# A change to a kernel

A Trainium2 kernel in raw Bass. Each change is traced through the code before it is run; then its result is given, and at the end why.

## The inputs

From the reference program:

~~~python
kernel_name = 'mk_seq_preln_d1_jaxref_r4_85e362'
_drawn_inputs = setup_inputs
def setup_inputs(seed: int=0):
    np.random.seed(seed)
    _w = jnp.asarray
    def _L0_attn_setup():
        import jax, jax.numpy as jnp
        import numpy as np
        B, S, D, H = (2, 512, 256, 16)
        HD = D // H
        key = jax.random.key(seed)
        ks = jax.random.split(key, 5)
        return {'x': jax.random.normal(ks[0], (B, S, D), dtype=jnp.float32), 'qkv_w': jax.random.normal(ks[1], (3 * D, D), dtype=jnp.float32) * (1.0 / np.sqrt(D)), 'qkv_b': jax.random.normal(ks[2], (3 * D,), dtype=jnp.float32) * 0.02, 'proj_w': jax.random.normal(ks[3], (D, D), dtype=jnp.float32) * (1.0 / np.sqrt(D)), 'proj_b': jax.random.normal(ks[4], (D,), dtype=jnp.float32) * 0.02}
    _L0_attn_in = _L0_attn_setup()
    def _L0_ffn_setup():
        import jax, jax.numpy as jnp
        import numpy as np
        FP8_MAX = 448.0
        key = jax.random.key(seed)
        k_x, k_w, k_b = jax.random.split(key, 3)
        B, S, IN, OUT = (4, 2048, 256, 256)
        x = jax.random.normal(k_x, (B, S, IN), dtype=jnp.float32)
        w_fp32 = jax.random.normal(k_w, (OUT, IN), dtype=jnp.float32)
        weight_fp8 = w_fp32.astype(jnp.float8_e4m3fn).astype(jnp.float32)
        bias = jax.random.normal(k_b, (OUT,), dtype=jnp.float32)
        input_scale = jnp.ones((1,), dtype=jnp.float32)
        weight_scale = jnp.ones((1,), dtype=jnp.float32)
        return {'x': x, 'weight_fp8': weight_fp8, 'bias': bias, 'input_scale': input_scale, 'weight_scale': weight_scale}
    _L0_ffn_in = _L0_ffn_setup()
    _d = {'L0_attn_x': _L0_attn_in['x'], 'L0_attn_qkv_w': _L0_attn_in['qkv_w'], 'L0_attn_qkv_b': _L0_attn_in['qkv_b'], 'L0_attn_proj_w': _L0_attn_in['proj_w'], 'L0_attn_proj_b': _L0_attn_in['proj_b'], 'L0_ffn_weight_fp8': _L0_ffn_in['weight_fp8'], 'L0_ffn_bias': _L0_ffn_in['bias'], 'L0_ffn_input_scale': _L0_ffn_in['input_scale'], 'L0_ffn_weight_scale': _L0_ffn_in['weight_scale']}
    _x0 = _d['L0_attn_x']
    _d['L0_attn_x'] = jax.random.normal(jax.random.fold_in(jax.random.key(seed), 1), (16, 512, 256), dtype=_x0.dtype)
    del _x0
    return _d
def setup_inputs(seed=0):
    import zlib
    import numpy as np
    out = dict(_drawn_inputs(seed))
    spreads = {}
    factors = {}
    for name, (base, spread) in spreads.items():
        noise = np.random.default_rng([zlib.crc32(name.encode()), seed]).standard_normal(out[name].shape)
        drawn = base * np.exp(spread * noise) if base else spread * noise
        out[name] = jnp.asarray(drawn.astype(out[name].dtype))
    for name, factor in factors.items():
        out[name] = (out[name] * factor).astype(out[name].dtype)
    return out
~~~

## The kernel

This version passes the check below. Parts that the changes do not touch are left out, as marked.

~~~python
from contextlib import ExitStack
import concourse.bass as bass
from concourse import mybir
F32 = mybir.dt.float32
BF16 = mybir.dt.bfloat16
F32R = mybir.dt.float32r
U32 = mybir.dt.uint32
ALU = mybir.AluOpType
ACT = mybir.ActivationFunctionType
AX_X = mybir.AxisListType.X
P = 128
B, S, D, H = 16, 512, 256, 16
HD = D // H
SCALE = float(HD) ** -0.5
EPS = 1e-5
NJ = S // P
NC = D // P
HT = P // HD
NT = H // HT
Q_PARTS = [0, 0, 1]
K_PARTS = [0, 1, 0]
PAIRS = [(0, 0), (0, 1), (1, 0)]
KR = HD * len(Q_PARTS)
NM = 2
KM = KR + NM
HALF = P // 2
NS = HT // 2
# ... lines 28 to 30 left out
FP8_ROUND = 1.5 * 2.0 ** 20
EXPONENT = 0x7F800000
# ... lines 33 to 54 stand in the diff
    with ExitStack() as ctx:
        def sb(name, shape, dt=F32):
            return ctx.enter_context(nc.sbuf_tensor(name, shape, dt))
        def ps(name, shape):
            return ctx.enter_context(nc.psum_tensor(name, shape, F32))
        def sem(name):
            return ctx.enter_context(nc.semaphore(name))
        wqkv_p = sb("wqkv_p", [P, 2, NC, 3 * D], F32R)
        wproj_p = sb("wproj_p", [P, 2, NC, D], F32R)
# ... lines 64 to 81 left out
        xn = sb("xn", [P, NJ, D])
        xnT = sb("xnT", [P, S])
        xnT_p = sb("xnT_p", [P, 2, NC, S], F32R)
        parts = sb("parts", [P, 2 * NT, 2, S])
# ... lines 86 to 93 stand in the diff
        on = sb("on", [P, S // 32, 32])
        oT = sb("oT", [P, S])
        oT_p = sb("oT_p", [P, 2, NT, S], F32R)
        xres = sb("xres", [P, NJ, D])
        h = sb("h", [P, NJ, D])
# ... lines 99 to 114 left out
        ps_s = ps("ps_s", [P, 2, 2, S])
        ps_o = ps("ps_o", [P, S])
        ps_m = ps("ps_m", [P, S])
# ... lines 118 to 124 left out
        ones = sem("ones")
        ks_ones = sem("ks_ones")
# ... lines 127 to 133 stand in the diff
        qk_done = sem("qk_done")
        v_done = sem("v_done")
        s_done = sem("s_done")
        mt_done = sem("mt_done")
# ... lines 138 to 142 left out
        xnT_ready = sem("xnT_ready")
        oT_high = sem("oT_high")
        whole_ready = sem("whole_ready")
        v_ready = sem("v_ready")
        exp_done = sem("exp_done")
        hqT_ready = sem("hqT_ready")
# ... lines 149 to 154 left out
        max_done = sem("max_done")
        nmax_split = sem("nmax_split")
# ... lines 157 to 160 left out
        h_ready = sem("h_ready")
        pow2 = sem("pow2")
        round_c = sem("round_c")
        y_ready = sem("y_ready")
# ... lines 165 to 168 left out
        oT_low = sem("oT_low")
        high_ready = sem("high_ready")
        low_ready = sem("low_ready")
# ... lines 172 to 178 left out
        hq_ready = sem("hq_ready")
        def past(count):
# ... lines 181 to 187 stand in the diff
                    prepare()
            finish(B - 1)
        block = ctx.enter_context(nc.Block())
        @block.sync
        def _(sp):
            sp.dma_start(xin[0][:], x_d[0]).then_inc(x_in[0], 16)
            sp.dma_start(ident[:], eye).then_inc(ident_in, 16)
            sp.dma_start(b_qk[:], qk_bT).then_inc(ident_in, 16)
            sp.dma_start(wqkv, qkv_wT.rearrange("(c p) e -> p c e", p=P)).then_inc(w_in, 16)
            for dst, src in ((wproj, proj_wT.rearrange("(c p) e -> p c e", p=P)), (b_v[:], v_bT),
# ... lines 198 to 202 left out
                sp.dma_start(dst, src).then_inc(consts, 16)
            sp.wait_ge(ones, 1)
            for par in range(2):
                for t in range(NT):
                    for g in range(2):
# ... lines 208 to 214 stand in the diff
                if past(b - 1):
                    sp.wait_ge(xn_ready, b - 1)
                settled()
                sp.dma_start(xin[par][:], x_d[bass.ds(b, 1)].rearrange("a p j d -> (a p) j d")).then_inc(x_in[par], 16)
            def reload(b, par):
                if past(b):
# ... lines 221 to 307 stand in the diff
                        pe.wait_ge(wqkv_ready, 2)
                first = (n % 2) * D + (n // 2) * P
                for m, (pw, px) in enumerate(PAIRS):
                    for c in range(NC):
# ... lines 312 to 319 stand in the diff
                        for c in range(NC):
                            last = nc.tensor.matmul(ps_m[:, j * D:(j + 1) * D], xnT_p[:, px, c, tok],
# ... lines 322 to 340 stand in the diff
                        for t in range(NT):
                            last = nc.tensor.matmul(bank[:, j * D:(j + 1) * D], oT_p[:, px, t, tok],
# ... lines 343 to 367 stand in the diff
                        for part in range(2):
                            last = nc.tensor.matmul(bank[:, j * D:(j + 1) * D], hqT[:, c, tok], wlin_p[:, part, c, :],
                                                    start=(c == 0 and part == 0),
                                                    stop=(c == NC - 1 and part == 1))
                last.then_inc(lin_done, 1)
# ... lines 373 to 382 stand in the diff
                keys = slice((2 * kp + w // 2) * P, (2 * kp + w // 2 + 1) * P)
                rows = slice(HALF * g, HALF * g + KM)
                nc.tensor.matmul(ps_t[:, g, :], ks[par][rows, slot, keys], qs[par][rows, slot, :],
                                 start=True, stop=True).then_inc(st_done, 1)
            def scores(b, par, s, g, first, last):
                t, slot = s // (STEPS // 2), s // NJ
                if first:
                    if s in (0, STEPS // 2):
                        pe.wait_ge(stacked[t][par], 96 * (b - par) + 192)
                    if past(STEPS * b + s - 1):
                        pe.wait_ge(max_done, STEPS * b + s - 1)
                queries = slice(s % NJ * P, (s % NJ + 1) * P)
                rows = slice(HALF * g, HALF * g + KR)
# ... lines 396 to 399 left out
            def values(b, par, n, a):
                t, odd, kp = n // 4, n // 2 % 2, n % 2
                if a == 0:
                    if n == 0:
                        pe.wait_ge(v_ready, 2 * b + 2)
                    pe.wait_ge(exp_done, 2 * (STEPS * b + 4 * n + 4))
                    if kp == 0:
# ... lines 407 to 455 stand in the diff
                last.then_inc(bias_done, 1)
            def finish(b):
# ... lines 458 to 464 stand in the diff
                    for c in range(NC):
                        for j in range(2):
                            last = nc.tensor.transpose(psb[:, (2 * c + j) * P:(2 * c + j + 1) * P],
# ... lines 468 to 474 stand in the diff
        def _(act):
            def exps(b, s, a):
                n, w = s // 4, s % 4
                if w == 0 and a == 0 and past(UNITS * b + n - 1):
                    act.wait_ge(pv_done, UNITS * b + n - 1)
                if isinstance(b, int) and b == 0 and s == 0:
                    act.wait_ge(const_v, 9)
                act.wait_ge(st_done, 2 * (STEPS * b + s) + a + 1)
                nc.scalar.activation(pt[n % 2][:, w % 2 + 2 * a, w // 2, :], ps_t[:, a, :], ACT.Exp, scale=SCALE).then_inc(exp_done, 1)
            def copy_v(b, par, half):
                act.wait_ge(v_done, 2 * b + half + 1)
                if isinstance(b, int) and b == 0:
                    act.wait_ge(ones, 3)
                if past(UNITS * (b - 1)):
                    act.wait_ge(pv_done, UNITS * (b - 1))
                nc.scalar.copy(vt[par][:, 2 * half:2 * half + 2, :, 0:HD],
                               ps_m[:].rearrange("p (j h e) -> p j h e", j=2, h=H)).then_inc(v_ready, 1)
# ... lines 492 to 499 left out
            def copy_oT(b, t):
                act.wait_ge(oT_ready, NT * b + t + 1)
                if past(b):
                    act.wait_ge(proj_done, 2 * b)
                nc.scalar.copy(oT_p[:, 0, t, :], oT[:]).then_inc(oT_high, 1)
            def copy_qk(b, par, n):
                t, bias = n // 2, b_qk[:, (n % 2) * NT + n // 2:(n % 2) * NT + n // 2 + 1]
                bank = ps_s[:, n // 2, n % 2, :] if isinstance(b, int) and b == 0 else ps_m[:]
                act.wait_ge(qk_done, 4 * b + n + 1)
                if past(b):
                    act.wait_ge(stacked[t][1 - par], 96 * (b - 2 + par) + 192)
                if b == 0:
                    nc.scalar.activation(parts[:, n, 0, :].bitcast(F32R), bank, ACT.Identity, bias=bias)
                nc.scalar.activation(parts[:, n, 1, :], bank, ACT.Identity, bias=bias).then_inc(whole_ready, 1)
            def copy_hqT(b):
                act.wait_ge(xq_done, b + 1)
                if past(b):
                    act.wait_ge(lin_done, 2 * b)
# ... lines 518 to 538 stand in the diff
                    act.wait_ge(xq_done, b + half + 1)
                    if half == 0:
                        act.wait_ge(lin_done, 2 * b)
                    nc.scalar.copy(hqT[:, :, 2 * half * P:2 * (half + 1) * P],
                                   ps_t[:, half, :].bitcast(BF16)[:, 0:S].rearrange("p (c n) -> p c n", c=NC)
                                   ).then_inc(hqT_ready, 1)
# ... lines 545 to 549 left out
        def _(dve):
            def prepare():
# ... lines 552 to 565 left out
                dve.tensor_copy(b_v_rep, b_v[:].unsqueeze(2).to_broadcast([P, NT, P])).then_inc(const_v, 1)
                dve.tensor_copy(wproj_p[:, 0], wproj).then_inc(const_v, 1)
                dve.wait_ge(bias_done, 1)
                dve.tensor_tensor(b_proj[:], ps_m[:, 0:D], b_proj[:], ALU.add).then_inc(const_v, 1)
# ... lines 570 to 572 left out
                dve.tensor_scalar(wlin_rest, wlin, s_w[:, 0:1], None, ALU.mult).then_inc(const_v, 1)
                dve.wait_ge(const_v, 7)
                dve.tensor_copy(wlin_p[:, 0], wlin_rest).then_inc(const_v, 1)
# ... lines 576 to 586 stand in the diff
                    if past(b):
                        dve.wait_ge(xn_ready, b)
                dve.bn_stats(st1[:, j, :], xin[par][:, j, :]).then_inc(ln1_sums, 1)
            def ln1_finish(b):
                dve.wait_ge(ln1_sums, NJ * b + NJ)
                dve.sem_inc(met, 1)
                for j in range(NJ):
                    last = dve.bn_aggr(mv1[:, j, :], st1[:, j, :])
                last.then_inc(ln1_mv, 1)
# ... lines 596 to 598 left out
            def ln2_sum(b, j):
                if j == 0 and past(b):
                    dve.wait_ge(hn_ready, b)
                if j % 2 == 0:
                    dve.wait_ge(h_ready, 2 * b + j // 2 + 1)
                    dve.sem_inc(met, 1)
                dve.bn_stats(st2[:, j, :], h[:, j, :]).then_inc(ln2_sums, 1)
            def ln2_finish(b):
                dve.wait_ge(ln2_sums, NJ * b + NJ)
                dve.sem_inc(met, 1)
                for j in range(NJ):
                    last = dve.bn_aggr(mv2[:, j, :], st2[:, j, :])
                last.then_inc(ln2_mv, 1)
# ... lines 612 to 627 stand in the diff
                if past(4 * b + g):
                    dve.wait_ge(on_ready, 4 * b + g)
                dve.transpose(ot[:].rearrange("p a c -> p (a c)"), ps_o[:]).then_inc(ot_ready, 1)
            def out_reciprocal(b, g):
                dve.wait_ge(ot_ready, 4 * b + g + 1)
                dve.reciprocal(rden[:], ot[:, :, HD]).then_inc(rden_ready, 1)
            def out_back(b, t):
                dve.wait_ge(on_ready, 4 * b + 2 * t + 2)
                if past(NT * b + t):
                    dve.wait_ge(oT_low, NT * b + t)
                dve.transpose(oT[:], on[:].rearrange("p a c -> p (a c)")).then_inc(oT_ready, 1)
            def add_residual(b, half, bank=ps_m[:]):
# ... lines 640 to 647 stand in the diff
            def power_of_two(b):
                dve.wait_ge(clipped, b + 1)
                dve.tensor_scalar(cr[:].bitcast(U32), hn[:].bitcast(U32), EXPONENT, None,
                                  ALU.bitwise_and).then_inc(pow2, 1)
            def rounding_constant(b):
                dve.wait_ge(pow2, b + 1)
                dve.tensor_scalar(cr[:], cr[:], FP8_MIN_NORMAL, FP8_ROUND, ALU.max, ALU.mult).then_inc(round_c, 1)
            def finish_linear(b, half, bank=ps_m[:], halves=False):
# ... lines 656 to 658 left out
                tok = slice(2 * half, 2 * half + 2)
                dve.scalar_tensor_tensor(out=h[:, tok, :].rearrange("p j d -> p (j d)"), in0=bank,
                                         scalar=s_in[:, 0:1], in1=h[:, tok, :].rearrange("p j d -> p (j d)"),
# ... lines 662 to 706 stand in the diff
                dve.wait_ge(rden_ready, 4 * b + 4)
                dve.tensor_tensor(on[:, :, HD:2 * HD], ot[:, :, 0:HD],
                                  rden[:].unsqueeze(2).to_broadcast([P, S // 32, HD]), ALU.mult).then_inc(on_ready, 1)
                out_back(b, 1)
                dve.wait_ge(oT_high, NT * b + 2)
                dve.tensor_tensor(oT_p[:, 1, 1, :], oT[:], oT_p[:, 0, 1, :].bitcast(F32),
                                  ALU.subtract).then_inc(oT_low, 1)
# ... lines 714 to 753 left out
        def _(pool):
# ... lines 755 to 775 left out
            def low_oT(b, t):
                pool.wait_ge(oT_high, NT * b + t + 1)
                if past(b):
                    pool.wait_ge(proj_done, 2 * b)
                pool.tensor_tensor(oT_p[:, 1, t, :], oT[:], oT_p[:, 0, t, :].bitcast(F32),
                                   ALU.subtract).then_inc(oT_low, 1)
            def add_bias(b):
                pool.wait_ge(xr_in, 16 * b + 16)
                if isinstance(b, int) and b == 0:
                    pool.wait_ge(const_v, 9)
                pool.tensor_tensor(xres[:], xres[:], b_proj[:].unsqueeze(1).to_broadcast([P, NJ, D]),
                                   ALU.add).then_inc(res_ready, 1)
# ... lines 788 to 793 left out
            def out_divide(b, g):
                pool.wait_ge(rden_ready, 4 * b + g + 1)
                if g % 2 == 0 and past(NT * b + g // 2):
                    pool.wait_ge(oT_ready, NT * b + g // 2)
                half = slice(HD * (g % 2), HD * (g % 2) + HD)
                pool.tensor_tensor(on[:, :, half], ot[:, :, 0:HD], rden[:].unsqueeze(2).to_broadcast([P, S // 32, HD]),
                                   ALU.mult).then_inc(on_ready, 1)
# ... lines 801 to 815 left out
            def add_linear_bias(b):
                pool.wait_ge(hn_ready, b + 1)
                pool.tensor_tensor(h[:], h[:], b_lin[:].unsqueeze(1).to_broadcast([P, NJ, D]),
                                   ALU.add).then_inc(hb_ready, 1)
            def round_fp8(b):
                pool.wait_ge(round_c, b + 1)
                pool.tensor_tensor(hn[:], hn[:], cr[:], ALU.add).then_inc(sum_c, 1)
                pool.wait_ge(sum_c, b + 1)
                if past(b):
# ... lines 825 to 864 stand in the diff
                    tok = slice(2 * half, 2 * half + 2)
# ... lines 866 to 868 left out
                    pool.tensor_scalar(rs2[:, tok], rs2[:, tok], s_inv[:, 0:1], 0.0, ALU.mult,
                                       ALU.add).then_inc(rs2_ready, 1)
                for half in range(2):
                    tok = slice(2 * half, 2 * half + 2)
                    pool.wait_ge(hn_ready, b + half + 1)
# ... lines 874 to 880 stand in the diff
    import numpy as np
    import concourse.bacc as bacc
# ... lines 883 to 893 stand in the diff
    nc = bacc.Bacc("TRN2", target_bir_lowering=False, num_devices=1)
    arrays = {f"in_{k}": np.ascontiguousarray(v) for k, v in a.items()}
    args = [nc.dram_tensor(k, v.shape, mybir.dt.from_np(v.dtype), kind="ExternalInput").ap()
            for k, v in arrays.items()]
    out = nc.dram_tensor("out_0", (B, S, D), F32, kind="ExternalOutput").ap()
# ... lines 899 to 901 left out
~~~

## The check

Each version is built for the chip and then run in the instruction-level simulator with its race detector on. The run must end, and the outputs must be finite and agree with the reference within bounds. A version can fail by a data race, a semaphore race, a deadlock, NaN or inf, wrong values, a read of memory that it has not written, or a refusal by the build. The simulator fills memory that was never written with NaN and refuses most reads of bytes that still belong to an earlier tile. The race detector takes semaphore waits and drains, with what follows from them, as order. Queue order serves between TensorE's matmuls and transposes, except in the row-tile case below; on another engine it does not order a compute instruction's write after an earlier compute instruction's read, whatever the distance. It also counts as data races, when nothing orders them, two engines on one PSUM bank and 32-partition quadrant, reads included; two matmuls from different row tiles of one tiling mode into one bank and quadrant; and two Pool instructions in which different Q7 cores both read or both write the same 16 partitions, the cores being counted from each operand's start partition. A wait on an engine's compute instruction covers its earlier compute instructions. Most reads of SBUF or PSUM bytes last written under another tensor's name are refused, padding included.

## Change 1, to the kernel above

~~~diff
--- before.py
+++ after.py
@@ -33,22 +33,25 @@
 STEPS = 32
 UNITS = STEPS // 4
 NSLOT = B + 3
-PROJECT_V = (4, 6)
-PROJECT_OUT = (8, 10)
-TRANSPOSE_X = (12, 14)
-PROJECT_QK = (16, 18, 20, 22)
-TRANSPOSE_MAX = (25, 5)
-TRANSPOSE_HQ = 26
-LINEAR = (28, 30)
-OUT_BLOCKS = (11, 19, 27, 3)
-OUT_BACK = (22, 5)
-COPY_OT = (24, 6)
-LN1_SUM = (5, 7, 15, 17)
-LN1_END = 29
-LN2_SUM = (9, 9, 12, 12)
-LN2_END = 13
-POWER_OF_TWO = 18
-ROUNDING_CONSTANT = 20
+HALF_STEPS = STEPS // 2
+QUARTER = STEPS // 4
+NQ = 4
+PROJECT_V = (30, 0)
+TRANSPOSE_X = (2, 4)
+PROJECT_QK = (6, 12, 20, 22)
+TRANSPOSE_HQ = 10
+LINEAR = (14, 18)
+PROJECT_OUT = (26, 28)
+TRANSPOSE_MAX = (8, 16, 24, 1)
+OUT_BLOCKS = (27, 3, 11, 19)
+OUT_BACK = (6, 21)
+COPY_OT = (8, 23)
+LN1_SUM = (7, 10, 12, 13)
+LN1_END = 15
+LN2_SUM = (27, 29, 29, 29)
+LN2_END = 30
+POWER_OF_TWO = 4
+ROUNDING_CONSTANT = 5
 def block_kernel(nc, x, qkv_wT, qk_bT, v_bT, proj_wT, proj_b, lin_wT, lin_b, in_scale, w_scale, eye, out):
     x_d = x.rearrange("b (p j) d -> b p j d", j=NJ)
     out_d = out.rearrange("b (p j) d -> b p j d", j=NJ)
@@ -86,8 +89,8 @@
         qs = [sb(f"qs{i}", [P, NT * NS, S], F32R) for i in range(2)]
         ks = [sb(f"ks{i}", [P, NT * NS, S], F32R) for i in range(2)]
         vt = [sb(f"vt{i}", [P, NJ, H, VW]) for i in range(2)]
-        mx = sb("mx", [P, NT, 2, NS * NJ])
-        nmax = sb("nmax", [HT * NJ, NT, NM, P])
+        mx = sb("mx", [P, NQ, 2, QUARTER])
+        nmax = sb("nmax", [2 * QUARTER, 2, NM, P])
         pt = [sb(f"pt{i}", [P, 4, 2, S]) for i in range(2)]
         ot = sb("ot", [P, S // 32, 32])
         rden = sb("rden", [P, S // 32])
@@ -127,7 +130,7 @@
         x_in = [sem(f"x_in{i}") for i in range(2)]
         xr_in = sem("xr_in")
         stacked = [[sem(f"stacked{t}{i}") for i in range(2)] for t in range(NT)]
-        rows_in = [sem(f"rows_in{t}") for t in range(NT)]
+        rows_in = [sem(f"rows_in{r}") for r in range(NQ)]
         stored = sem("stored")
         met = sem("met")
         xt_done = sem("xt_done")
@@ -181,7 +184,7 @@
             return not isinstance(count, int) or count > 0
         def run_slots(eng, slot, finish, prepare=None):
             def present(u):
-                return lambda behind: 0 <= u - behind < B
+                return lambda behind, ends=B: 0 <= u - behind < ends
             for u in range(NSLOT - 1):
                 slot(u, u % 2, present(u))
                 if u == 0 and prepare:
@@ -208,7 +211,7 @@
                         for i in range(NM):
                             row = HALF * g + KR + i
                             sp.dma_start(ks[par][row:row + 1, NS * t:NS * (t + 1), :].bitcast(F32),
-                                         nmax[NS * NJ * g:NS * NJ * (g + 1), t, i, :]).then_inc(ks_ones, 16)
+                                         nmax[:, t, i, :]).then_inc(ks_ones, 16)
             def settled():
                 sp.sem_inc(met, 1)
             def load(b, par):
@@ -221,87 +224,96 @@
                     sp.wait_ge(hq_ready, b)
                 settled()
                 sp.dma_start(xres[:], x_d[bass.ds(b, 1)].rearrange("a p j d -> (a p) j d")).then_inc(xr_in, 16)
-            def stack(b, par, t):
-                sp.wait_ge(low_ready, 4 * b + 2 * t + 2)
+            def stack(b, par, n):
+                t = n // 2
+                sp.wait_ge(low_ready, 4 * b + n + 1)
                 settled()
                 if past(2 * STEPS * (b - 2) + (t + 1) * STEPS):
                     sp.wait_ge(st_done, 2 * STEPS * (b - 2) + (t + 1) * STEPS)
                 settled()
-                for r, (pq, pk) in enumerate(zip(Q_PARTS, K_PARTS)):
+                dst, picks = (qs, Q_PARTS) if n % 2 == 0 else (ks, K_PARTS)
+                for r, part in enumerate(picks):
                     for g in range(2):
                         rows = slice(HALF * g + HD * r, HALF * g + HD * (r + 1))
-                        half = slice(HALF * g, HALF * (g + 1))
-                        for dst, src in ((qs, parts[half, 2 * t, pq, :]), (ks, parts[half, 2 * t + 1, pk, :])):
-                            sp.dma_start(dst[par][rows, NS * t:NS * (t + 1), :].bitcast(F32),
-                                         src).then_inc(stacked[t][par], 16)
-            def rows(b, par, t):
-                sp.wait_ge(nmax_split, 4 * b + 2 * t + 2)
+                        sp.dma_start(dst[par][rows, NS * t:NS * (t + 1), :].bitcast(F32),
+                                     parts[HALF * g:HALF * (g + 1), n, part, :]).then_inc(stacked[t][par], 16)
+            def rows(b, par, r):
+                sp.wait_ge(nmax_split, 8 * b + 2 * r + 2)
                 settled()
                 for g in range(2):
                     for i in range(NM):
                         row = HALF * g + KR + i
-                        sp.dma_start(qs[par][row:row + 1, NS * t:NS * (t + 1), :].bitcast(F32),
-                                     nmax[NS * NJ * g:NS * NJ * (g + 1), t, i, :]).then_inc(rows_in[t], 16)
-            def store(b, par):
-                sp.wait_ge(y_ready, 2 * b + 2)
+                        sp.dma_start(qs[par][row:row + 1, 2 * r:2 * r + 2, :].bitcast(F32),
+                                     nmax[QUARTER * g:QUARTER * (g + 1), r % 2, i, :]).then_inc(rows_in[r], 16)
+            def store(b, half):
+                sp.wait_ge(y_ready, 2 * b + half + 1)
                 settled()
-                sp.dma_start(out_d[bass.ds(b, 1)].rearrange("a p j d -> (a p) j d"), h[:]).then_inc(stored, 16)
+                sp.dma_start(out_d[b, :, 2 * half:2 * half + 2, :], h[:, 2 * half:2 * half + 2, :]).then_inc(stored, 16)
             def slot(u, par, present):
                 if present(2):
-                    rows(u - 2, par, 1)
+                    rows(u - 2, par, 3)
                 if present(-2):
                     load(u + 2, par)
+                if present(1):
+                    rows(u - 1, 1 - par, 0)
                 if present(0):
                     stack(u, par, 0)
-                if present(1):
-                    rows(u - 1, 1 - par, 0)
                 if present(2):
                     reload(u - 2, par)
+                if present(3):
+                    store(u - 3, 0)
+                if present(1):
+                    rows(u - 1, 1 - par, 1)
                 if present(0):
                     stack(u, par, 1)
                 if present(3):
-                    store(u - 3, 1 - par)
+                    store(u - 3, 1)
+                if present(0):
+                    stack(u, par, 2)
+                if present(1):
+                    rows(u - 1, 1 - par, 2)
+                if present(0):
+                    stack(u, par, 3)
             def finish(b):
                 for half in range(2):
-                    sp.wait_ge(y_ready, 2 * b + half + 1)
-                    sp.dma_start(out_d[b, :, 2 * half:2 * half + 2, :], h[:, 2 * half:2 * half + 2, :]).then_inc(stored, 16)
+                    store(b, half)
             load(1, 1)
             run_slots(sp, slot, finish)
-            sp.wait_ge(stored, 16 * (B + 1))
+            sp.wait_ge(stored, 32 * B)
         @block.tensor
         def _(pe):
             bank_user = [None, 0, 0]
-            def take_bank(u, name, n, behind):
-                last, m, b = bank_user[0], bank_user[1], u - bank_user[2]
+            def take_bank(name, n, b):
+                last, m, before = bank_user
                 if last in ("transpose_x", "project_qk", "project_v"):
-                    reader, value = {"transpose_x": (xnT_ready, 2 * b), "project_qk": (whole_ready, 4 * b),
-                                     "project_v": (v_ready, 2 * b)}[last]
+                    reader, value = {"transpose_x": (xnT_ready, 2 * before), "project_qk": (whole_ready, 4 * before),
+                                     "project_v": (v_ready, 2 * before)}[last]
                     pe.wait_ge(reader, value + m + 1)
                 elif last == "transpose_max":
-                    pe.wait_ge(nmax_split, 4 * b + 2 * m + 2)
+                    pe.wait_ge(nmax_split, 8 * before + 2 * m + 2)
                 elif last == "project_out":
-                    pe.wait_ge(h_ready, 2 * b + m + 1)
+                    pe.wait_ge(h_ready, 2 * before + m + 1)
                 elif last == "transpose_hq":
-                    pe.wait_ge(hqT_ready, b + 1)
+                    pe.wait_ge(hqT_ready, before + 1)
                 elif last == "linear":
-                    pe.wait_ge(y_ready, 2 * b + m + 1)
+                    pe.wait_ge(y_ready, 2 * before + m + 1)
                 elif last == "bias":
                     pe.wait_ge(const_v, 4)
-                bank_user[:] = [name, n, behind]
+                bank_user[:] = [name, n, b]
             def transpose_x(u, c):
-                first = isinstance(u, int) and u == 0
+                first = u == 0
                 bank = ps_t[:, c, :] if first else ps_m[:]
                 if not first:
-                    take_bank(u, "transpose_x", c, 0)
+                    take_bank("transpose_x", c, u)
                 pe.wait_ge(xn_ready, u + 1)
                 for j in range(NJ):
                     last = nc.tensor.transpose(bank[:, j * P:(j + 1) * P], xn[:, j, c * P:(c + 1) * P], ident[:])
                 last.then_inc(xt_done, 1)
             def project_qk(u, n):
-                start = isinstance(u, int) and u == 0
+                start = u == 0
                 bank = ps_s[:, n // 2, n % 2, :] if start else ps_m[:]
                 if not start:
-                    take_bank(u, "project_qk", n, 0)
+                    take_bank("project_qk", n, u)
                 if n == 0:
                     pe.wait_ge(xnT_low, 2 * u + 2)
                     if start:
@@ -312,8 +324,8 @@
                         last = nc.tensor.matmul(bank, wqkv_p[:, pw, c, first:first + P], xnT_p[:, px, c, :],
                                                 start=(m == 0 and c == 0), stop=(m == 2 and c == NC - 1))
                 last.then_inc(qk_done, 1)
-            def project_v(u, half):
-                take_bank(u, "project_v", half, 1)
+            def project_v(b, half):
+                take_bank("project_v", half, b)
                 for j in range(2):
                     tok = slice((2 * half + j) * P, (2 * half + j + 1) * P)
                     for m, (pw, px) in enumerate(PAIRS):
@@ -322,19 +334,19 @@
                                                     wqkv_p[:, pw, c, 2 * D:3 * D],
                                                     start=(m == 0 and c == 0), stop=(m == 2 and c == NC - 1))
                 last.then_inc(v_done, 1)
-            def transpose_max(u, t, behind):
-                take_bank(u, "transpose_max", t, behind)
-                pe.wait_ge(max_done, STEPS * (u - behind) + (t + 1) * STEPS // 2)
-                nc.tensor.transpose(ps_m[0:HT * NJ, 0:P], mx[:, t].rearrange("p g c -> p (g c)"),
+            def transpose_max(b, r):
+                take_bank("transpose_max", r, b)
+                pe.wait_ge(max_done, STEPS * b + (r + 1) * QUARTER)
+                nc.tensor.transpose(ps_m[0:2 * QUARTER, 0:P], mx[:, r].rearrange("p g c -> p (g c)"),
                                     ident[:]).then_inc(mt_done, 1)
-            def project_out(u, half, bank=None):
+            def project_out(b, half, bank=None):
                 if bank is None:
-                    take_bank(u, "project_out", half, 3)
+                    take_bank("project_out", half, b)
                     bank = ps_m[:]
-                if isinstance(u, int) and u == 3:
+                if b == 0:
                     pe.wait_ge(const_v, 9)
                 if half == 0:
-                    pe.wait_ge(oT_low, NT * (u - 3) + NT)
+                    pe.wait_ge(oT_low, NT * b + NT)
                 for j in range(2):
                     tok = slice((2 * half + j) * P, (2 * half + j + 1) * P)
                     for m, (pw, px) in enumerate(PAIRS):
@@ -343,25 +355,25 @@
                                                     wproj_p[:, pw, t, :],
                                                     start=(m == 0 and t == 0), stop=(m == 2 and t == NT - 1))
                 last.then_inc(proj_done, 1)
-            def transpose_hq(u):
-                take_bank(u, "transpose_hq", 0, 3)
-                if isinstance(u, int) and u == 3:
+            def transpose_hq(b):
+                take_bank("transpose_hq", 0, b)
+                if b == 0:
                     pe.wait_ge(const_v, 9)
-                pe.wait_ge(hq_ready, u - 3 + 1)
+                pe.wait_ge(hq_ready, b + 1)
                 psb = ps_m[:].bitcast(BF16)
                 for c in range(NC):
                     for j in range(NJ):
                         last = nc.tensor.transpose(psb[:, c * S + j * P:c * S + (j + 1) * P],
                                                    hq[:, j, c * P:(c + 1) * P], ident_b[:])
                 last.then_inc(xq_done, 1)
-            def linear(u, half, bank=None):
-                if isinstance(u, int) and u == 3:
+            def linear(b, half, bank=None):
+                if b == 0:
                     pe.wait_ge(const_v, 9)
                 if bank is None:
-                    take_bank(u, "linear", half, 3)
+                    take_bank("linear", half, b)
                     bank = ps_m[:]
                     if half == 0:
-                        pe.wait_ge(hqT_ready, u - 3 + 1)
+                        pe.wait_ge(hqT_ready, b + 1)
                 for j in range(2):
                     tok = slice((2 * half + j) * P, (2 * half + j + 1) * P)
                     for c in range(NC):
@@ -373,10 +385,10 @@
             def scores_t(b, par, s, g):
                 n, w = s // 4, s % 4
                 t, odd, kp = n // 4, n // 2 % 2, n % 2
-                slot = NS * t + 2 * (w % 2) + odd
-                if s in (0, STEPS // 2) and g == 0:
-                    pe.wait_ge(rows_in[t], 64 * b + 64)
-                    if isinstance(b, int) and b == 0:
+                slot = NS * t + 2 * odd + w % 2
+                if s % QUARTER == 0 and g == 0:
+                    pe.wait_ge(rows_in[s // QUARTER], 64 * b + 64)
+                    if b == 0:
                         pe.wait_ge(ks_ones, 16 * 16)
                 if past(2 * STEPS * b + 2 * s + g - 1):
                     pe.wait_ge(exp_done, 2 * STEPS * b + 2 * s + g - 1)
@@ -407,49 +419,51 @@
                         if past(4 * b + n // 2):
                             pe.wait_ge(ot_ready, 4 * b + n // 2)
                 for i in range(4):
-                    head = HT * t + 2 * i + odd
+                    head = HT * t + NS * (i // 2) + 2 * odd + i % 2
                     last = nc.tensor.matmul(ps_o[32 * i:32 * i + VW, :], vt[par][:, 2 * kp + a, head, :],
                                             pt[n % 2][:, i, a, :], start=(kp == 0 and a == 0),
                                             stop=(kp == 1 and a == 1))
                 if a == 1:
                     last.then_inc(pv_done, 1)
             def slot(u, par, present):
-                bank_user[2] += 1
                 for s in range(STEPS):
-                    if present(2):
-                        scores_t(u - 2, par, s, 0)
+                    bt, st = (u - 2, s + HALF_STEPS) if s < HALF_STEPS else (u - 1, s - HALF_STEPS)
+                    if 0 <= bt < B:
+                        scores_t(bt, bt % 2, st, 0)
                     if present(1):
                         scores(u - 1, 1 - par, s, 1, True, False)
-                    if present(2):
-                        scores_t(u - 2, par, s, 1)
+                    if 0 <= bt < B:
+                        scores_t(bt, bt % 2, st, 1)
                     if present(1):
                         scores(u - 1, 1 - par, s, 0, False, True)
-                    if s == TRANSPOSE_MAX[1] and present(2):
-                        transpose_max(u, 1, 2)
-                    if s in PROJECT_V and present(1):
-                        project_v(u, PROJECT_V.index(s))
-                    if s in PROJECT_OUT and present(3):
-                        project_out(u, PROJECT_OUT.index(s))
+                    if s == PROJECT_V[1] and present(1):
+                        project_v(u - 1, 1)
+                    if s == TRANSPOSE_MAX[3] and present(2):
+                        transpose_max(u - 2, 3)
+                    if s in TRANSPOSE_MAX[:3] and present(1):
+                        transpose_max(u - 1, TRANSPOSE_MAX.index(s))
                     if s in TRANSPOSE_X and present(0):
                         transpose_x(u, TRANSPOSE_X.index(s))
                     if s in PROJECT_QK and present(0):
                         project_qk(u, PROJECT_QK.index(s))
-                    if s == TRANSPOSE_MAX[0] and present(1):
-                        transpose_max(u, 0, 1)
                     if s == TRANSPOSE_HQ and present(3):
-                        transpose_hq(u)
+                        transpose_hq(u - 3)
                     if s in LINEAR and present(3):
-                        linear(u, LINEAR.index(s))
+                        linear(u - 3, LINEAR.index(s))
+                    if s in PROJECT_OUT and present(2, B - 1):
+                        project_out(u - 2, PROJECT_OUT.index(s))
+                    if s == PROJECT_V[0] and present(0):
+                        project_v(u, 0)
                     if s % 2:
-                        n = s // 4 - 1
-                        if n >= 0 and present(2):
-                            values(u - 2, par, n, s // 2 % 2)
-                        if n < 0 and present(3):
-                            values(u - 3, 1 - par, UNITS - 1, s // 2 % 2)
+                        n, a = st // 4 - 1, s // 2 % 2
+                        if n >= 0 and 0 <= bt < B:
+                            values(bt, bt % 2, n, a)
+                        if n < 0 and 0 <= bt - 1 < B - 1:
+                            values(bt - 1, 1 - bt % 2, UNITS - 1, a)
             def prepare():
                 pe.wait_ge(consts, 16 * 7)
                 pe.wait_ge(const_v, 2)
-                take_bank(0, "bias", 0, 0)
+                take_bank("bias", 0, 0)
                 for t in range(NT):
                     last = nc.tensor.matmul(ps_m[:, 0:D], b_v_rep[:, t, :], wproj[:, t, :],
                                             start=(t == 0), stop=(t == NT - 1))
@@ -458,7 +472,7 @@
                 for a in range(2):
                     values(b, b % 2, UNITS - 1, a)
                 for half in range(2):
-                    project_out(b + 3, half, ps_s[:, half, 0, :])
+                    project_out(b, half, ps_s[:, half, 0, :])
                 for half in range(2):
                     pe.wait_ge(hq_ready, b + half + 1)
                     psb = ps_t[:, half, :].bitcast(BF16)
@@ -468,7 +482,7 @@
                                                        hq[:, 2 * half + j, c * P:(c + 1) * P], ident_b[:])
                     last.then_inc(xq_done, 1)
                     pe.wait_ge(hqT_ready, b + half + 1)
-                    linear(b + 3, half, ps_s[:, half, 1, :])
+                    linear(b, half, ps_s[:, half, 1, :])
             pe.wait_ge(ident_in, 32)
             run_slots(pe, slot, finish, prepare)
         @block.scalar
@@ -518,21 +532,24 @@
                 nc.scalar.copy(hqT[:].rearrange("p c n -> p (c n)"), ps_m[:].bitcast(BF16)).then_inc(hqT_ready, 1)
             def slot(u, par, present):
                 for s in range(STEPS):
-                    if present(2):
-                        exps(u - 2, s, 0)
-                        exps(u - 2, s, 1)
-                    if s == COPY_OT[1] and present(3):
-                        copy_oT(u - 3, 1)
+                    bt, st = (u - 2, s + HALF_STEPS) if s < HALF_STEPS else (u - 1, s - HALF_STEPS)
+                    if 0 <= bt < B:
+                        exps(bt, st, 0)
+                        exps(bt, st, 1)
+                    if s == PROJECT_V[1] and present(1):
+                        copy_v(u - 1, 1 - par, 1)
                     if s == COPY_OT[0] and present(2):
                         copy_oT(u - 2, 0)
-                    if s in PROJECT_V and present(1):
-                        copy_v(u - 1, 1 - par, PROJECT_V.index(s))
+                    if s == COPY_OT[1] and present(2, B - 1):
+                        copy_oT(u - 2, 1)
                     if s in TRANSPOSE_X and present(0):
                         copy_xnT(u, TRANSPOSE_X.index(s))
                     if s in PROJECT_QK and present(0):
                         copy_qk(u, par, PROJECT_QK.index(s))
                     if s == TRANSPOSE_HQ and present(3):
                         copy_hqT(u - 3)
+                    if s == PROJECT_V[0] and present(0):
+                        copy_v(u, par, 0)
             def finish(b):
                 copy_oT(b, 1)
                 for half in range(2):
@@ -576,11 +593,11 @@
                 dve.wait_ge(const_v, 8)
                 dve.tensor_tensor(wlin_p[:, 1], wlin_rest, wlin_p[:, 0].bitcast(F32), ALU.subtract).then_inc(const_v, 1)
             def maxima(b, s):
-                t = s // (STEPS // 2)
-                if s in (0, STEPS // 2) and past(NT * (b - 1) + t + 1):
-                    dve.wait_ge(mt_done, NT * (b - 1) + t + 1)
+                r = s // QUARTER
+                if s % QUARTER == 0 and past(b):
+                    dve.wait_ge(mt_done, NQ * (b - 1) + r + 1)
                 dve.wait_ge(s_done, STEPS * b + s + 1)
-                dve.tensor_reduce(mx[:, t, :, s % (STEPS // 2)], ps_s[:, s % 2, :, :], AX_X, ALU.max).then_inc(max_done, 1)
+                dve.tensor_reduce(mx[:, r, :, s % QUARTER], ps_s[:, s % 2, :, :], AX_X, ALU.max).then_inc(max_done, 1)
             def ln1_sum(b, par, j):
                 if j == 0:
                     dve.wait_ge(x_in[par], 8 * (b - par) + 16)
@@ -612,16 +629,18 @@
                 dve.wait_ge(ln2_mv, b + 1)
                 dve.tensor_scalar(nm2[:], mv2[:, :, 0], -1.0, None, ALU.mult).then_inc(ln2_ready, 1)
                 dve.tensor_scalar(ve2[:], mv2[:, :, 1], EPS, None, ALU.add).then_inc(ln2_ready, 1)
-            def split_max(b, t):
-                dve.wait_ge(mt_done, NT * b + t + 1)
-                if past(b):
-                    dve.wait_ge(rows_in[t], 64 * b)
-                elif t == 0:
+            def split_max(b, r):
+                dve.wait_ge(mt_done, NQ * b + r + 1)
+                if r >= 2:
+                    dve.wait_ge(rows_in[r - 2], 64 * b + 64)
+                elif b > 0:
+                    dve.wait_ge(rows_in[r + 2], 64 * b)
+                elif r == 0:
                     dve.wait_ge(ks_ones, 16 * 16)
-                mT = ps_m[0:HT * NJ, 0:P]
-                dve.tensor_scalar(nmax[:, t, 0, :].bitcast(F32R), mT, -1.0, None, ALU.mult).then_inc(nmax_split, 1)
-                dve.wait_ge(nmax_split, 4 * b + 2 * t + 1)
-                dve.scalar_tensor_tensor(out=nmax[:, t, 1, :], in0=mT, scalar=-1.0, in1=nmax[:, t, 0, :],
+                mT = ps_m[0:2 * QUARTER, 0:P]
+                dve.tensor_scalar(nmax[:, r % 2, 0, :].bitcast(F32R), mT, -1.0, None, ALU.mult).then_inc(nmax_split, 1)
+                dve.wait_ge(nmax_split, 8 * b + 2 * r + 1)
+                dve.scalar_tensor_tensor(out=nmax[:, r % 2, 1, :], in0=mT, scalar=-1.0, in1=nmax[:, r % 2, 0, :],
                                          op0=ALU.mult, op1=ALU.subtract).then_inc(nmax_split, 1)
             def out_blocks(b, g):
                 dve.wait_ge(pv_done, UNITS * b + 2 * g + 2)
@@ -640,8 +659,8 @@
                 dve.wait_ge(proj_done, 2 * b + half + 1)
                 if half == 0:
                     dve.wait_ge(res_ready, b + 1)
-                    if past(b):
-                        dve.wait_ge(stored, 16 * b)
+                if past(b):
+                    dve.wait_ge(stored, 32 * (b - 1) + 16 * (half + 1))
                 tok = slice(2 * half, 2 * half + 2)
                 dve.tensor_tensor(h[:, tok, :].rearrange("p j d -> p (j d)"), bank,
                                   xres[:, tok, :].rearrange("p j d -> p (j d)"), ALU.add).then_inc(h_ready, 1)
@@ -662,45 +681,48 @@
                                          op0=ALU.mult, op1=ALU.add).then_inc(y_ready, 1)
             def slot(u, par, present):
                 for s in range(STEPS):
-                    if s == TRANSPOSE_MAX[1] and present(2):
-                        split_max(u - 2, 1)
-                    if s == TRANSPOSE_MAX[0] and present(1):
-                        split_max(u - 1, 0)
                     if present(1):
                         maxima(u - 1, s)
-                    if present(3):
-                        if s == OUT_BLOCKS[3]:
-                            out_blocks(u - 3, 3)
-                        if s in PROJECT_OUT:
-                            add_residual(u - 3, PROJECT_OUT.index(s))
-                        if s in LINEAR:
-                            finish_linear(u - 3, LINEAR.index(s))
-                    if s in OUT_BLOCKS[:3] and present(2):
+                    if s == TRANSPOSE_MAX[3] and present(2):
+                        split_max(u - 2, 3)
+                    if s in TRANSPOSE_MAX[:3] and present(1):
+                        split_max(u - 1, TRANSPOSE_MAX.index(s))
+                    if s == OUT_BLOCKS[0] and present(1):
+                        out_blocks(u - 1, 0)
+                    if s in OUT_BLOCKS[1:3] and present(2):
                         out_blocks(u - 2, OUT_BLOCKS.index(s))
-                    if present(3):
-                        if s == OUT_BLOCKS[3]:
-                            out_reciprocal(u - 3, 3)
-                        if s == OUT_BACK[1]:
-                            out_back(u - 3, 1)
-                        for j in range(NJ):
-                            if s == LN2_SUM[j]:
-                                ln2_sum(u - 3, j)
-                        if s == LN2_END:
-                            ln2_finish(u - 3)
-                        if s == POWER_OF_TWO:
-                            power_of_two(u - 3)
-                        if s == ROUNDING_CONSTANT:
-                            rounding_constant(u - 3)
+                    if s == OUT_BLOCKS[3] and present(2, B - 1):
+                        out_blocks(u - 2, 3)
+                    if s in PROJECT_OUT and present(2, B - 1):
+                        add_residual(u - 2, PROJECT_OUT.index(s))
+                    if s in LINEAR and present(3):
+                        finish_linear(u - 3, LINEAR.index(s))
                     if present(-1):
                         if s in LN1_SUM:
                             ln1_sum(u + 1, 1 - par, LN1_SUM.index(s))
                         if s == LN1_END:
                             ln1_finish(u + 1)
-                    if present(2):
-                        if s in OUT_BLOCKS[:3]:
-                            out_reciprocal(u - 2, OUT_BLOCKS.index(s))
-                        if s == OUT_BACK[0]:
-                            out_back(u - 2, 0)
+                    if present(2, B - 1):
+                        for j in range(NJ):
+                            if s == LN2_SUM[j]:
+                                ln2_sum(u - 2, j)
+                        if s == LN2_END:
+                            ln2_finish(u - 2)
+                    if present(3):
+                        if s == POWER_OF_TWO:
+                            power_of_two(u - 3)
+                        if s == ROUNDING_CONSTANT:
+                            rounding_constant(u - 3)
+                    if s == OUT_BACK[0] and present(2):
+                        out_back(u - 2, 0)
+                    if s == OUT_BACK[1] and present(2, B - 1):
+                        out_back(u - 2, 1)
+                    if s == OUT_BLOCKS[0] and present(1):
+                        out_reciprocal(u - 1, 0)
+                    if s in OUT_BLOCKS[1:3] and present(2):
+                        out_reciprocal(u - 2, OUT_BLOCKS.index(s))
+                    if s == OUT_BLOCKS[3] and present(2, B - 1):
+                        out_reciprocal(u - 2, 3)
             def finish(b):
                 out_blocks(b, 3)
                 out_reciprocal(b, 3)
@@ -825,40 +847,39 @@
                     pool.wait_ge(xq_done, b)
                 pool.tensor_tensor(hq[:], hn[:], cr[:], ALU.subtract).then_inc(hq_ready, 1)
             def slot(u, par, present):
-                later = not isinstance(u, int) or u > 0
-                if present(0):
-                    layernorm_x(u, par)
-                if present(3):
-                    out_divide(u - 3, 3)
-                    low_oT(u - 3, 1)
-                if present(0) and later:
+                if present(2):
+                    out_divide(u - 2, 1)
+                if present(0) and u > 0:
                     low_xnT(u, 0)
-                if present(2):
-                    out_divide(u - 2, 0)
-                if present(0) and later:
                     low_xnT(u, 1)
                 if present(3):
-                    layernorm_h(u - 3)
-                if present(0) and later:
+                    round_fp8(u - 3)
+                if present(0) and u > 0:
                     split(u, 0)
+                if present(3):
+                    add_linear_bias(u - 3)
+                if present(2):
+                    low_oT(u - 2, 0)
+                    out_divide(u - 2, 2)
+                if present(0) and u > 0:
                     split(u, 1)
                 if present(2):
-                    out_divide(u - 2, 1)
-                if present(3):
-                    round_fp8(u - 3)
-                    add_linear_bias(u - 3)
-                if present(0) and later:
+                    add_bias(u - 2)
+                if present(-1):
+                    layernorm_x(u + 1, 1 - par)
+                if present(2, B - 1):
+                    out_divide(u - 2, 3)
+                if present(0) and u > 0:
                     split(u, 2)
-                if present(2):
-                    low_oT(u - 2, 0)
-                if present(0) and later:
+                if present(2, B - 1):
+                    low_oT(u - 2, 1)
+                if present(0) and u > 0:
                     split(u, 3)
-                if present(2):
-                    out_divide(u - 2, 2)
-                    add_bias(u - 2)
+                if present(1):
+                    out_divide(u - 1, 0)
+                if present(2, B - 1):
+                    layernorm_h(u - 2)
             def prepare():
-                pool.memset(vt[0][:], 1.0).then_inc(ones, 1)
-                pool.memset(vt[1][:], 1.0).then_inc(ones, 1)
                 pool.wait_ge(low_ready, 4)
             def finish(b):
                 for half in range(2):
@@ -874,7 +895,10 @@
                     pool.tensor_tensor(h[:, tok], h[:, tok], b_lin[:].unsqueeze(1).to_broadcast([P, 2, D]),
                                        ALU.add).then_inc(hb_ready, 1)
             pool.memset(nmax[:], 1.0).then_inc(ones, 1)
+            pool.memset(vt[0][:], 1.0).then_inc(ones, 1)
+            pool.memset(vt[1][:], 1.0).then_inc(ones, 1)
             pool.wait_ge(half_set, 1)
+            layernorm_x(0, 0)
             run_slots(pool, slot, finish, prepare)
 def kernel(L0_attn_x, L0_attn_qkv_w, L0_attn_qkv_b, L0_attn_proj_w, L0_attn_proj_b,
            L0_ffn_weight_fp8, L0_ffn_bias, L0_ffn_input_scale, L0_ffn_weight_scale):
@@ -883,11 +907,12 @@
     from concourse.bass_utils import run_bass_kernel_spmd
     order = np.arange(2 * D).reshape(2 * NT, 2, NS, HD).transpose(0, 1, 3, 2).reshape(-1)
     order = np.concatenate([order, np.arange(2 * D, 3 * D)])
+    place = np.arange(D).reshape(NT, 2, 2, 2, HD).transpose(0, 1, 3, 2, 4).reshape(-1)
     a = {k: np.asarray(v) for k, v in dict(
         x=L0_attn_x, qkv_wT=np.asarray(L0_attn_qkv_w)[order].T,
         qk_bT=np.asarray(L0_attn_qkv_b)[order[:2 * D]].reshape(2 * NT, P).T,
-        v_bT=np.asarray(L0_attn_qkv_b)[2 * D:].reshape(NT, P).T,
-        proj_wT=np.asarray(L0_attn_proj_w).T, proj_b=L0_attn_proj_b,
+        v_bT=np.asarray(L0_attn_qkv_b)[2 * D:][place].reshape(NT, P).T,
+        proj_wT=np.asarray(L0_attn_proj_w).T[place], proj_b=L0_attn_proj_b,
         lin_wT=np.asarray(L0_ffn_weight_fp8).T, lin_b=L0_ffn_bias,
         in_scale=L0_ffn_input_scale, w_scale=L0_ffn_weight_scale,
         eye=np.eye(P, dtype=np.float32)).items()}
~~~

### Trace

1. The hunks in order.
   - Constants: new step numbers, QUARTER = 8, NQ = 4.
   - `mx` becomes [P,4,2,8]; `nmax` becomes [16,2,2,128], two slots shared by four quarters.
   - `rows_in` grows to four semaphores; `present` gets `ends`.
   - SP: `ks_ones` source, `stack` per n, `rows` per quarter, `store` per half into `stored`, new slot order, final wait 32*B.
   - PE: `take_bank` takes the batch; `scores_t` moves half a slot; heads are renumbered; `project_v` half 0 moves to slot u.
   - ACT, DVE, Pool: the same moves; `split_max` per quarter; the `stored` wait in `add_residual`; `vt` memsets and `layernorm_x(0, 0)` move to Pool's start.
   - Host: `place` permutes `v_bT` and `proj_wT`.

2. Head numbering. Step s uses slot `NS * t + 2 * odd + w % 2` in row group g, which by `order` is head 8t+4g+2odd+w%2. `exps` writes `pt` index i = w%2+2g. `values` takes `HT * t + NS * (i // 2) + 2 * odd + i % 2`, the same head. The output lands on oT row 32i+16·odd+e. `place` turns (t, i//2, odd, i%2, e) into (t, i//2, i%2, odd, e), which is that row. `v_bT` is permuted alike and meets only `wproj` in the bias matmul. The numbers agree.

3. Maxima. Step s writes `mx[:, s//8, :, s%8]`. The transpose gives row 8g + s%8 in `ps_m[0:16, 0:128]`. `rows` sends 8×128 = 1024 elements to `qs[...][row, 2r:2r+2, :]`, 2×512 = 1024, and slots 2r, 2r+1 are those of steps 8r to 8r+7. The `ks_ones` source is 16×128 = 2048 into 4×512. Shapes hold.

4. Can a quarter overwrite `nmax` while a DMA reads it? r=2 and 3 wait `rows_in[r - 2]` at 64b+64, four DMAs of 16 each. r=0 and 1 of b>0 wait `rows_in[r + 2]` at 64b. The first use waits `ks_ones` 256, all 16 DMAs. Each is a full count on its own semaphore, so slot reuse is closed.

5. `mx` reuse: `maxima` waits `mt_done` at 4(b-1)+r+1, after the transpose of that quarter. The old rows of `qs` are safe too: `rows(b, r)` follows `mt_done`, issued on PE after the scores of batch b-2, which end at step 15 of slot b.

6. Does the half-slot shift still meet its producers? In slot u the quarters of u-1 are transposed at 8, 16, 24 and at 1 of the next slot; `scores_t` needs them at 16, 24, next 0 and next 8. `values` n=1 of u-1 ends at 27, n=3 of u-2 at 3, n=5 at 11, n=7 at 19, equal to `OUT_BLOCKS = (27, 3, 11, 19)`. For u=17, bt is 16 from step 16, so unit 7 of batch 15 is left to `finish`. These agree.

7. SP order against deadlock in a middle slot. `rows(u-1, 0)` needs step 8 and is wanted at 16. Before `rows(u-1, 1)`, wanted at 24, stand `stack(u, 0)` (step 6 and Pool's `split`), `reload` (`hq_ready`, from DVE step 5 and Pool) and `store(u-3, 0)` (step 14). `stack(u, 2)` needs `st_done` through step 15 and `project_qk` at 20, before `rows(u-1, 2)`, wanted in the next slot. `stack` totals 12 DMAs per t, 192, matching the PE waits. No cycle is visible.

8. Bank `ps_m`: each `take_bank` waits for the last reader. In slot 0, `project_v(0, 0)` is first, then the bias waits `v_ready` 1, then `project_v(0, 1)` waits `const_v` 4. `copy_v` waits `ones` 3, and Pool now sets both `vt` tiles at its start. Whether the V columns of `wqkv_p` are ready at that earlier point rests on left-out lines behind `wqkv_ready`; no guess is made.

9. The `h` buffer. SP issues `store(u-3, 0)`, then `rows(u-1, 1)`, `stack(u, 1)`, then `store(u-3, 1)`. Both do `.then_inc(stored, 16)` on the one semaphore. `store` waits only `y_ready, 2 * b + half + 1`; nothing waits on `stored` between them. For batch 0 in slot 3 both DMAs may be in flight together.

10. The reader: `add_residual(1, 0)` at step 26 of slot 3 runs `dve.wait_ge(stored, 32 * (b - 1) + 16 * (half + 1))`, which is stored ≥ 16. Which increments can meet it? Those of `store(0, 0)`, those of `store(0, 1)`, or a mixture. The Trainium skill's DMA page states that two DMAs in flight sharing a semaphore can let a wait pass before the first has landed, because the later DMA's engine completions fill the count, and that completion is not FIFO per issuing engine. Then h[:, 0:2] is overwritten while `store(0, 0)` may still be reading it.

11. Does anything else order the first store's completion before that wait? `store(0, 1)` needs `y_ready` 2, from DVE's `finish_linear` at step 18, which does not look at `stored`. DVE's other waits before step 26 concern `rows_in`, PE, Pool and ACT, and none of them shows that this one has completed. Nor does `store(0, 1)` wait for DVE's step 26. `settled()` only increments `met`. The removed code waited `stored, 16 * b`, one DMA per batch, a full count. Half 1's wait, 32, is full; half 0's is partial in every batch from 1 on.

12. Remaining places. `ln2_sum` at 27 and 29 follows `add_residual` at 26 and 28. `copy_v(b)` waits `pv_done` 8(b-1), reached at step 19 of slot b, before step 30. SP's last wait, 32·16 = 512, equals 32 stores of 16.

13. Weighing: head order, quarters, banks and queue order hold on the printed lines. The one fault found is the shared `stored` semaphore, whose half-count wait either half's store can meet. It is a semaphore ambiguity first, with the write over `h` as its consequence. The hidden weight split is a smaller doubt. The forecast is a report of a semaphore race on `stored`.

Verdict before the run: it fails with a semaphore race (chance of passing: 17 in 100).

### Result

The version failed with a semaphore race.

~~~text
SemaphoreRace: DVE (I-11501) waits for semaphore $120 stored >= 16, which can be met by SP (I-277) (incremented it to 16) and also by SP (I-296) (incremented it to 32): on hardware the wait may pass after either.
~~~

## Trying a fix

Step 10 already names this fault: for b = 1, half 0, the DVE wait `stored >= 16` can be met by I-277, `store(0, 0)`, or I-296, `store(0, 1)`. Each half needs its own semaphore, so that every 16 b is a full count of that half.

~~~diff
--- before.py
+++ after.py
@@ -132,5 +132,5 @@
         stacked = [[sem(f"stacked{t}{i}") for i in range(2)] for t in range(NT)]
         rows_in = [sem(f"rows_in{r}") for r in range(NQ)]
-        stored = sem("stored")
+        stored = [sem(f"stored{half}") for half in range(2)]
         met = sem("met")
         xt_done = sem("xt_done")
@@ -249,5 +249,5 @@
                 sp.wait_ge(y_ready, 2 * b + half + 1)
                 settled()
-                sp.dma_start(out_d[b, :, 2 * half:2 * half + 2, :], h[:, 2 * half:2 * half + 2, :]).then_inc(stored, 16)
+                sp.dma_start(out_d[b, :, 2 * half:2 * half + 2, :], h[:, 2 * half:2 * half + 2, :]).then_inc(stored[half], 16)
             def slot(u, par, present):
                 if present(2):
@@ -280,5 +280,6 @@
             load(1, 1)
             run_slots(sp, slot, finish)
-            sp.wait_ge(stored, 32 * B)
+            for half in range(2):
+                sp.wait_ge(stored[half], 16 * B)
         @block.tensor
         def _(pe):
@@ -661,5 +662,5 @@
                     dve.wait_ge(res_ready, b + 1)
                 if past(b):
-                    dve.wait_ge(stored, 32 * (b - 1) + 16 * (half + 1))
+                    dve.wait_ge(stored[half], 16 * b)
                 tok = slice(2 * half, 2 * half + 2)
                 dve.tensor_tensor(h[:, tok, :].rearrange("p j d -> p (j d)"), bank,
~~~

Each half's next store follows `y_ready` of its batch, hence `add_residual` and its wait for the previous store of that half. No uncounted increment can then fill the count. Both final waits of 256 cover sixteen stores each. The patch costs one more semaphore and assumes that no left-out line uses `stored`. A later fault, such as a data race in a left-out helper, may still have been hidden, but the printed waits for `rows_in`, `stacked` and `ps_m` recount well. Chance of passing: 83 in 100.

The patched version passed the check.

The pass confirms that a semaphore per half closes the reported race; the patched version was not run on a chip. The patch cures the fault. Both half stores can still overlap, so it gives up only one more semaphore. The forecast's assumption that no left-out line uses `stored` was a guess about unprinted code, and the run raised nothing against it. The printed code shows no other place to mend.

## Why change 1 failed

The rule, from the Trainium skill's DMA page, is that with two DMAs in flight on one semaphore, engine completions of the later can fill a count before the earlier is done. Before the change each middle slot stored a whole batch in one DMA, so `16 * b` was a full count; only the end had two, under a full final wait.

A chip is exposed too: DVE could overwrite `h[:, tok, :]` while the first store still reads it, putting wrong bytes in `out` (not run).

The trace in hindsight. The forecast before the first run was right, and by the real cause. Steps 9 to 11 decided it. Step 11's half 1 value recounts: 32·(b-1)+32 = 32b, every increment issued by then; half 0's 32b-16 is partial.

Other recounts hold: 1024 and 2048 elements in step 3, 192 per `stacked` semaphore in step 7, 512 in step 12. Step 11's list of DVE's other waits leaves out `x_in` in `ln1_sum`, which waits for a load issued before the two stores, so its conclusion stands.

Step 8 left the `wqkv_ready` order to unprinted lines; the patched version keeps that part of the change, so the result settles it for the check. Steps 4 to 8 are likewise borne out there. The trace named no second fault, and the patched run showed none.

To carry over. When one DMA per iteration is split into two that increment the same semaphore, check whether any wait sits at a partial count while both can be in flight. If one does, give the transfers that are waited for separately their own semaphores, as the Trainium skill's DMA page advises for in-flight slots, or order the later transfer after that wait or after the earlier one's completion. Transfers that share a semaphore are sound where every wait is for the full count of all that can be in flight, as with the four DMAs on each `rows_in`.
